# Transformer decoder layer with self-attention, cross-attention and gated LoRA feed-forward

A Trainium2 kernel in raw Bass, and a series of changes to it. Each change is traced through the code, then its result is given.

The kernel places its SBUF buffers at fixed addresses, uses all eight PSUM banks by number, and gives each engine its own instruction stream inside one block. Self-attention runs over NI = 32 groups of four heads: Pool packs split query and key parts, PE transposes and multiplies them, DVE subtracts row maxima, Scalar takes exponentials, and PE forms the values. Cross-attention then runs in XG = 8 rounds of four heads, and the last phase applies gates, a base product, LoRA products and a layer norm to NT = 8 tiles of 128 rows. Weights and activations are split into high and low parts and multiplied in three passes. Named semaphores with running counts order every hand-over between engines, including the reuse of buffers and banks.

## The inputs

The reference program's inputs, by name, type and shape:

~~~text
x: float32 [4, 256, 512]
ctx_4096: float32 [4, 64, 512]
mask_1x1xSxS2_ff0: float32 [1, 1, 256, 64]
L0_attn_qkv_w: float32 [512, 1536]
L0_attn_qkv_b: float32 [1536]
L0_attn_out_w: float32 [512, 512]
L0_attn_out_b: float32 [512]
L0_xattn_q_proj_w: float32 [4096, 512]
L0_xattn_k_proj_w: float32 [1024, 512]
L0_xattn_v_proj_w: float32 [1024, 512]
L0_xattn_o_proj_w: float32 [512, 4096]
L0_xattn_q_norm_w: float32 [128]
L0_xattn_k_norm_w: float32 [128]
L0_ffn_gate_w: float32 [8, 512]
L0_ffn_base_w: float32 [512, 512]
L0_ffn_base_b: float32 [512]
L0_ffn_lora_A: float32 [8, 16, 512]
L0_ffn_lora_B: float32 [8, 512, 16]
~~~

## The kernel

This version passes the check below. Parts that the changes do not touch are left out, as marked.

~~~python
from contextlib import ExitStack
import concourse.bass as bass
from concourse import mybir
ALU = mybir.AluOpType
ACT = mybir.ActivationFunctionType
AX = mybir.AxisListType
F32 = mybir.dt.float32
F32R = mybir.dt.float32r
BF16 = mybir.dt.bfloat16
P = 128
B, SEQ, E = 4, 256, 512
NT = B * SEQ // P
KC = E // P
H, D = 32, 16
HQ = H // 4
NI = B * HQ
XH, XG, XD, XS = 32, 8, 128, 64
XR = XH // XG
NE, R = 8, 16
EPS = 1e-5
MASK_VAL = -66504.0
MASK_A, MASK_B = -1632.0, 163.0
KB = 1024
PASSES = ((0, 0), (0, 1), (1, 0))
assert MASK_A * MASK_B == 4 * MASK_VAL
def decoder_layer(nc, xT, x, ctxT, mask, wqkv, qkvb, wout, outb, wqT, wkT, wvT, woT, qn, kn,
                  gateT, baseT, baseb, loraAT, loraB, rope, ident, causal, order, out):
    with ExitStack() as ctx:
        base_at = 16512
        def at(name, kb, shape, dt):
            return nc.alloc_sbuf_tensor_at(name, shape, dt, offset=base_at + int(kb * KB))
        def sem(name):
            return ctx.enter_context(nc.semaphore(name))
        ps = ctx.enter_context(nc.psum_tensor("ps", [P, 8, 512], F32))
        KTx = at("KTx", 0, [P, XG, B * XS], F32)
        VTx = at("VTx", 8, [P, XG, B * XS], F32)
        c0 = 16
        identf = at("identf", c0, [P, P], F32)
        maskx = at("maskx", c0 + 0.5, [P, 2, XS], F32)
        outbs = at("outbs", c0 + 1, [P, E], F32)
        basebs = at("basebs", c0 + 3, [P, E], F32)
        causb = at("causb", c0 + 5, [P, 2, SEQ], BF16)
        diagb = at("diagb", c0 + 6, [P, P], BF16)
        ropes = at("ropes", c0 + 6.25, [P, 2, 2, D], F32)
        mhalf = at("mhalf", c0 + 6.5625, [P, 8], F32)
        wqn = at("wqn", c0 + 6.625, [P, 1], F32)
        wkn = at("wkn", c0 + 6.6875, [P, 1], F32)
        wqk = at("wqk", c0 + 6.75, [P, 1], F32)
        orders = at("orders", c0 + 6.8125, [P, NE], F32)
        small = at("small", c0 + 7, [P, 256], F32)
        junk = at("junk", 207, [P, P], F32)
# ... lines 52 to 55 left out
        ctxraw = at("ctxraw", 124, [P, KC, B * XS], F32)
        knat = at("knat", 96, [P, 4, 512], F32)
        wraw = at("wraw", 72, [P, 3, KC, 512], F32)
        ws = at("ws", 24, [P, 2, 3, KC, 512], F32R)
        xraw = at("xraw", 120, [P, 2, KC, P], F32)
        xs = at("xs", 132, [P, 2, 2, KC, P], F32R)
        qraw = at("qraw", 96, [P, 2, 512], F32)
        qrot = at("qrot", 100, [P, 2, 512], F32)
        qkvbs = at("qkvbs", 104, [P, 3, 512], F32)
        causf = at("causf", 118, [P, 2, SEQ], F32)
        qk = at("qk", 142, [P, NI, 2, 2, 64], F32)
        vx = at("vx", 174, [P, NI, 2, 4, D], F32)
        att = at("att", 191, [P, NI, 2, 64], F32)
        sb = at("sb", 104, [P, 2, 2, 4, SEQ], F32)
        pts = at("pts", 120, [P, 2, 512], F32)
        pack = at("pack", 84, [P, 2, 2, 4, 64], F32)
        qkt = at("qkt", 128, [P, 2, 2, SEQ], F32R)
        vst = at("vst", 140, [P, 2, 2, 4, 2 * D], F32)
        ot = at("ot", 138, [P, SEQ], F32)
# ... lines 75 to 145 left out
        NCONST = 10
        def over(ap, n):
            return ap.unsqueeze(len(ap.shape)).broadcast_to([*ap.shape, n])
        def heads(ap, n):
            return ap.rearrange("p (a b) -> p a b", a=n)
        def pt_bank(j):
            return (6, 0)[j % 2]
        def vws(b):
            return (vwa, vwb)[b // 2][:, b % 2]
        def f_bank(t):
            return (t + NT // 2) % NT if isinstance(t, int) else t - NT // 2
        def y_bank(c):
            return (7, 4)[c]
        block = ctx.enter_context(nc.Block())
        @block.sync
        def _(sp):
# ... lines 162 to 200 left out
            sp.dma_start(garaw[:, :, NE:], loraAT).then_inc(d_f, 16)
            sp.dma_start(lbs[:], loraB).then_inc(d_f, 16)
            def wq_load(g, j):
                sp.wait_ge(wq_lo, XR * g + j - (XR - 1))
                sp.wait_ge(wq_hi, XR * g + j - (XR - 1))
                sp.dma_start(wqraw[:, j], wqT[XR * g + j]).then_inc(d_wq[j], 16)
            def wx_load(g, j):
                sp.wait_ge(wx_lo, XR * g + j - (XR - 1))
                sp.wait_ge(wx_hi, XR * g + j - (XR - 1))
                sp.dma_start(wxraw[:, j], woT[XR * g + j]).then_inc(d_wx[j], 16)
# ... lines 211 to 230 left out
        def _(pool):
            def minus(hi, lo, raw):
                return nc.gpsimd.tensor_tensor(lo, raw, hi.bitcast(F32), ALU.subtract)
            nc.gpsimd.memset(ones[:], 1.0).then_inc(consts_ready, 1)
            nc.gpsimd.memset(mhalf[:], -0.5).then_inc(consts_ready, 1)
            pool.wait_ge(consts_ready, 2)
            pool.wait_ge(d_ctx, 16)
            pool.wait_ge(ctx_hi, 1)
# ... lines 239 to 243 left out
            for u in range(4):
                pool.wait_ge(k_ms, u + 1)
                nc.gpsimd.tensor_tensor(small[:, 32 + 4 * u:36 + 4 * u], small[:, 16 + 4 * u:20 + 4 * u],
                                        mhalf[:, 0:4], ALU.pow).then_inc(k_r, 1)
            def w_low(n):
                pool.wait_ge(d_w[n], 16)
                pool.wait_ge(w_hi, n + 1)
                minus(ws[:, 0, n], ws[:, 1, n], wraw[:, n]).then_inc(w_lo, 1)
# ... lines 252 to 254 left out
                pool.wait_ge(x_hi, s + 1)
                minus(xs[:, s, 0], xs[:, s, 1], xraw[:, s]).then_inc(x_lo, 1)
            pool.wait_ge(w_lo, 2)
            w_low(2)
            with pool.Fori(1, NT // 2) as u:
                for s in range(2):
                    pool.wait_ge(d_x[s], 16 * u + 16)
                    pool.wait_ge(x_hi, 2 * u + s + 1)
                    minus(xs[:, s, 0], xs[:, s, 1], xraw[:, s]).then_inc(x_lo, 1)
            nc.gpsimd.memset(pack[:], 0.0).then_inc(pack_hi, 1)
            nc.gpsimd.memset(vst[:], 1.0).then_inc(v_ready, 1)
            pool.wait_ge(pack_hi, 1)
            pool.wait_ge(v_ready, 1)
            def pack_qk(i):
                pool.wait_ge(tr_k, i + 1)
                for a in range(2):
                    nat = qk[:, i, :, a, :].rearrange("p c (j d) -> p c j d", j=4)
                    hi = pack[:, a, :, :, 0:D]
                    hi2 = pack[:, a, :, :, (1 + a) * D:(2 + a) * D]
                    lo = pack[:, a, :, :, (2 - a) * D:(3 - a) * D]
                    nc.gpsimd.tensor_copy(hi.bitcast(F32R), nat).then_inc(pack_hi, 1)
                    nc.gpsimd.tensor_copy(hi2.bitcast(F32R), nat).then_inc(pack_hi, 1)
                    pool.wait_ge(pack_hi, 4 * i + 2 * a + 3)
                    pool.sem_inc(pool_passed, 1)
                    nc.gpsimd.tensor_tensor(lo, nat, hi, ALU.subtract).then_inc(packed, 1)
            def v_copy(i, par):
                nc.gpsimd.tensor_copy(vst[:, par, :, :, 0:D], vx[:, i]).then_inc(v_ready, 1)
            pool.wait_ge(rope_done, 2 * 2 + 1)
            pack_qk(0)
            v_copy(0, 0)
            pack_qk(1)
            pool.wait_ge(rope_done, 2 * NT + 1)
            with pool.Fori(1, NI // 2) as u:
                for par in range(2):
                    i = 2 * u + par
                    pack_qk(i)
                    pool.wait_ge(pts_free, 4 * i - 6)
                    v_copy(i - 1, 1 - par)
            pool.wait_ge(pts_free, 4 * NI - 6)
            v_copy(NI - 1, 1)
            def wq_low(h, j):
                pool.wait_ge(wq_hi, h + 1)
                minus(wqs[:, j, 0], wqs[:, j, 1], wqraw[:, j]).then_inc(wq_lo, 1)
            pool.wait_ge(wo_hi, 1)
            minus(wos[:, 0], wos[:, 1], woraw[:]).then_inc(wo_lo, 1)
            wq_low(0, 0)
            wq_low(1, 1)
            with pool.Fori(0, NT // 2) as u:
                for s in range(2):
                    pool.wait_ge(d_xres[s], 16 * u + 16)
                    nc.gpsimd.tensor_tensor(xres[:, s], xres[:, s], outbs[:], ALU.add).then_inc(o_res, 1)
                    pool.wait_ge(o_ve, 2 * u + s + 1)
                    nc.gpsimd.tensor_tensor(small[:, 64 + s:65 + s], small[:, 62 + s:63 + s], mhalf[:, 0:1],
                                            ALU.pow).then_inc(o_rstd, 1)
            def prob_of(j):
                return prob[:, j // 2, :, j % 2, :]
            def query_rms(h):
                pool.wait_ge(n_sb, h + 1)
                nc.gpsimd.tensor_tensor(small[:, 80:88], small[:, 72:80], mhalf[:], ALU.pow).then_inc(n_r, 1)
            def add_mask(h, j):
                p = prob_of(j)
                m = maskx[:].unsqueeze(1).broadcast_to([P, B, 2, XS])
                pool.wait_ge(p_scaled, h + 1)
                nc.gpsimd.tensor_tensor(p.rearrange("p (b c) k -> p b c k", b=B),
                                        p.rearrange("p (b c) k -> p b c k", b=B), m, ALU.add).then_inc(p_masked, 1)
            def less_max(h, j):
                pool.wait_ge(p_max, h + 1)
                nc.gpsimd.tensor_tensor(prob_of(j), prob_of(j), over(small[:, 88:96], XS),
                                        ALU.subtract).then_inc(p_sub, 1)
            def over_sum(h, j):
                pool.wait_ge(p_rec, h + 1)
                nc.gpsimd.tensor_tensor(prob_of(j), prob_of(j), over(small[:, 104:112], XS),
                                        ALU.mult).then_inc(p_norm, 1)
            def wx_low(h, j):
                pool.wait_ge(wx_hi, h + 1)
                minus(wxs[:, j, 0], wxs[:, j, 1], wxraw[:, j]).then_inc(wx_lo, 1)
            def finish(g, more):
                h = XR * g + 3
                less_max(h, 3)
                wx_low(h, 3)
                over_sum(h, 3)
                if more:
                    wq_low(h + 4, 3)
# ... lines 338 to 366 left out
            attend(0, True)
            with pool.Fori(1, XG - 1) as g:
                finish(g - 1, True)
                attend(g, True)
            finish(XG - 2, True)
            attend(XG - 1, False)
            finish(XG - 1, False)
            pool.wait_ge(b_hi, 1)
            minus(gas[:, 0], gas[:, 1], garaw[:]).then_inc(b_lo, 1)
            pool.wait_ge(b_hi, 2)
            minus(bases[:, 0], bases[:, 1], baseraw[:]).then_inc(b_lo, 1)
            with pool.Fori(0, NT // 2) as u:
                for s in range(2):
                    pool.wait_ge(f_ve, 2 * u + s + 1)
                    nc.gpsimd.tensor_tensor(small[:, 162 + s:163 + s], small[:, 160 + s:161 + s], mhalf[:, 0:1],
                                            ALU.pow).then_inc(f_rstd, 1)
                    pool.wait_ge(f_x2, 2 * u + s + 1)
                    nc.gpsimd.tensor_tensor(yacc[:, 2 * u + s], x2c[:, s], basebs[:], ALU.add).then_inc(f_bias, 1)
            with pool.Fori(0, NT // 2) as u:
                for s in range(2):
                    pool.wait_ge(h_ve, 2 * u + s + 1)
                    nc.gpsimd.tensor_tensor(small[:, 182 + s:183 + s], small[:, 180 + s:181 + s], mhalf[:, 0:1],
                                            ALU.pow).then_inc(h_rstd, 1)
        @block.scalar
        def _(act):
            def copy(dst, src):
                return nc.scalar.activation(dst, src, ACT.Copy)
            act.sem_inc(q_free, 2)
            act.sem_inc(g_sb, 2)
            for u in range(4):
                act.wait_ge(k_mm, u + 1)
                for g in range(4):
                    act.wait_ge(k_sq, 4 * u + g)
                    nc.scalar.activation(junk[:], ps[:, u, g * XD:(g + 1) * XD], ACT.Square,
                                         accum_out=small[:, 4 * u + g:4 * u + g + 1]).then_inc(k_sq, 1)
            act.wait_ge(dve_consts, 1)
            for u in range(4):
                act.wait_ge(k_tr, u + 1)
                n, t = u // 2, u % 2
                nc.scalar.activation(KTx[:, 4 * n:4 * n + 4, t * P:(t + 1) * P], heads(ps[:, 4 + u % 2, :], 4),
                                     ACT.Copy, scale=wqk[:, 0:1]).then_inc(k_done, 1)
            def q_out(i):
                act.wait_ge(tr_q, i + 1)
                copy(qkt[:, 0].rearrange("p a b -> p (a b)"), ps[:, 0, :]).then_inc(qt_ready, 1)
            def k_out(i):
                act.wait_ge(tr_k, i + 2)
                copy(qkt[:, 1].rearrange("p a b -> p (a b)"), ps[:, 1, :]).then_inc(kt_ready, 1)
            def pt_out(i, k_next):
                for f in range(4):
                    act.wait_ge(pt_mm, 4 * i + f + 1)
                    act.wait_ge(pts_free, 4 * i + f + 1)
                    copy(pts[:, f % 2], ps[:, pt_bank(f), :]).then_inc(pt_sb, 1)
                    if f == 1 and k_next:
                        k_out(i + 2)
            def exps(i, par, c):
                act.wait_ge(s_free, 2 * i + c + 3)
                nc.scalar.activation(sb[:, par, c], sb[:, par, c], ACT.Exp, scale=0.25).then_inc(s_exp, 1)
            def ot_out(i, first=False):
                act.wait_ge(pts_free, 4 * i + 6)
                if not first:
                    act.wait_ge(ob_mm, i)
                copy(ot[:], ps[:, 7, 0:SEQ]).then_inc(ot_sb, 1)
            def a_copies(u, s):
                act.wait_ge(o_norm, HQ * (u + 1))
                copy(heads(attc[:, s], HQ), att[:, bass.ds(u * HQ, HQ), s, :]).then_inc(a_copy, 1)
            def a_parts(u, s):
                t = 2 * u + s
                act.wait_ge(a_tr, t + 1)
                copy(aT[:, s, 0], heads(ps[:, 2 + s, :], 4)).then_inc(a_hi, 1)
            def x1_parts(u, s):
                t = 2 * u + s
                act.wait_ge(x1_tr, t + 1)
                copy(x1T[:, 0, :, bass.ds(t * P, P)], heads(ps[:, 6 + s, :], 4)).then_inc(x1_hi, 1)
                copy(yacc[:, t], x1c[:, s]).then_inc(y_init, 1)
            act.sem_inc(y_init, 2)
            q_out(0)
            k_out(0)
            q_out(1)
            k_out(1)
            exps(0, 0, 0)
            exps(0, 0, 1)
            q_out(2)
            pt_out(0, True)
            exps(1, 1, 0)
            ot_out(0, True)
            exps(1, 1, 1)
            with act.Fori(1, NI // 2 - 1) as u:
                for par in range(2):
                    i = 2 * u + par
                    q_out(i + 1)
                    pt_out(i - 1, True)
                    exps(i, par, 0)
                    ot_out(i - 1)
                    exps(i, par, 1)
            for i in (NI - 2, NI - 1):
                if i < NI - 1:
                    q_out(i + 1)
                pt_out(i - 1, i < NI - 1)
                exps(i, i % 2, 0)
                ot_out(i - 1)
                exps(i, i % 2, 1)
                a_copies(0, i % 2)
            pt_out(NI - 1, False)
            a_parts(0, 0)
            ot_out(NI - 1)
            act.wait_ge(a_tr, 1)
            a_copies(1, 0)
            a_parts(0, 1)
            with act.Fori(1, NT // 2 - 1) as u:
                act.wait_ge(a_tr, 2 * u)
                a_copies(u, 1)
                a_parts(u, 0)
# ... lines 479 to 490 left out
            def q_parts(g, j, nh):
                act.wait_ge(q_mm, 8 * g + 2 * j + nh + 1)
                sl = slice(nh * 512, nh * 512 + 512)
                nc.scalar.activation(sq[:, j % 2, sl], ps[:, nh, :], ACT.Square)
                copy(qT[:, j % 2, sl], ps[:, nh, :]).then_inc(q_free, 1)
            def xt_high(g, k):
                act.wait_ge(xt_mm, 4 * g + k + 1)
                copy(pT[:, 0, k // 2, 4 * (k % 2):4 * (k % 2) + 4, :], heads(ps[:, 4, :], 4)).then_inc(xt_hi, 1)
            def norm_row(g, j):
                act.wait_ge(n_mm, XR * g + j + 1)
                copy(nrow[:], ps[:, 3, 0:SEQ]).then_inc(n_row, 1)
            def vw_high(g, n):
                act.wait_ge(vw_mm, 8 * g + n + 2)
# ... lines 504 to 508 left out
            def exp_of(g, j):
                act.wait_ge(p_sub, XR * g + j + 1)
                p = prob[:, j // 2, :, j % 2, :]
                nc.scalar.activation(p, p, ACT.Exp).then_inc(p_exp, 1)
            def z_high(g):
                act.wait_ge(vw_mm, 8 * g + 1)
                copy(vsp[:, 0], VTx[:, g, :]).then_inc(z_hi, 1)
# ... lines 516 to 578 left out
            def x2_parts(t, s):
                act.wait_ge(f_tr, t + 1)
                copy(x2T[:, 0, :, bass.ds(t * P, P)], heads(ps[:, s, :], 4)).then_inc(f_hi, 1)
            def gates_out(t, s):
                act.wait_ge(g_mm, t + 1)
                copy(gl[:, t], ps[:, 2 + s, 0:NE + P]).then_inc(g_sb, 1)
# ... lines 585 to 592 left out
            act.wait_ge(r_step, 8)
            nc.scalar.activation(wts[:, 2], wts[:, 2], ACT.Exp).then_inc(r_exp, 1)
            for n in range(2):
                act.wait_ge(l_tr, n + 1)
                copy(lowT[:, 4 * n:4 * n + 4], heads(ps[:, 2 + n, :], 4)).then_inc(l_sb, 1)
            def sum_out(t, s):
                act.wait_ge(l_mm, t + 1)
                act.wait_ge(h_out, t + 1)
                copy(fo[:, s], ps[:, f_bank(t), :]).then_inc(h_sum, 1)
            for t in range(NT // 2):
                sum_out(t, t % 2)
# ... lines 604 to 607 left out
        def _(dve):
            tt = nc.vector.tensor_tensor
            def high(hi, raw):
                return nc.vector.tensor_copy(hi, raw)
            def stats(src, at6, at2, step, n):
                nc.vector.bn_stats(small[:, at6:at6 + 6], src).then_inc(step, 1)
                dve.wait_ge(step, n + 1)
                dve.sem_inc(dve_passed, 1)
                nc.vector.bn_aggr(small[:, at2:at2 + 2], small[:, at6:at6 + 6]).then_inc(step, 1)
                dve.wait_ge(step, n + 2)
            dve.sem_inc(qkv_free, 6)
# ... lines 619 to 626 left out
            def kv_high(n):
                dve.wait_ge(d_kv[n], 16)
                high(kvs[:, n % 2, 0], kvraw[:, n]).then_inc(kv_hi, 1)
            def key_ms(u):
                dve.wait_ge(k_sq, 4 * u + 4)
                nc.vector.tensor_scalar(small[:, 16 + 4 * u:20 + 4 * u], small[:, 4 * u:4 * u + 4], 1.0 / XD, EPS,
                                        ALU.mult, ALU.add).then_inc(k_ms, 1)
            def key_scale(u):
                dve.wait_ge(k_r, u + 1)
                tt(heads(knat[:, u], 4), heads(ps[:, u, :], 4), over(small[:, 32 + 4 * u:36 + 4 * u], XD),
                   ALU.mult).then_inc(k_nat, 1)
            def kv_low(n):
                dve.wait_ge(kv_hi, n + 1)
                dve.wait_ge(kv_lo, n)
                tt(kvs[:, n % 2, 1], kvraw[:, n], kvs[:, n % 2, 0].bitcast(F32), ALU.subtract).then_inc(kv_lo, 1)
            def value_out(v):
                dve.wait_ge(v_mm, v + 1)
                nc.vector.tensor_copy(VTx[:, 2 * v:2 * v + 2], heads(ps[:, 6 + v % 2, :], 2)).then_inc(v_done, 1)
            def w_high(n):
                dve.wait_ge(d_w[n], 16)
                high(ws[:, 0, n], wraw[:, n]).then_inc(w_hi, 1)
            def x_high(u, s):
                dve.wait_ge(d_x[s], 16 * u + 16)
                high(xs[:, s, 0], xraw[:, s]).then_inc(x_hi, 1)
# ... lines 651 to 678 left out
            value_out(3)
            nc.vector.tensor_copy(causb[:], causf[:]).then_inc(dve_consts, 1)
            nc.vector.tensor_scalar(diagb[:], identf[:], MASK_A, None, ALU.mult).then_inc(dve_consts, 1)
            dve.wait_ge(kv_lo, 4)
            def project(u, s, more):
                t = 2 * u + s
                dve.wait_ge(rope_done, 2 * t + 1)
                for n in range(2):
                    dve.wait_ge(qkv_mm, 3 * t + n + 1)
                    tt(qraw[:, n], ps[:, 3 * s + n, :], qkvbs[:, n], ALU.add).then_inc(qkv_free, 1)
                dve.wait_ge(qkv_mm, 3 * t + 3)
                tt(vx[:, bass.ds(u * HQ, HQ), s, :, 0:D],
                   ps[:, 3 * s + 2, :].rearrange("p (a j d) -> p a j d", a=HQ, j=4),
                   qkvbs[:, 2].rearrange("p (a j d) -> p a j d", a=HQ, j=4), ALU.add).then_inc(qkv_free, 1)
                dve.wait_ge(qkv_free, 3 * t + 8)
                raw = qraw[:].rearrange("p n (h d) -> p (n h) d", d=D)
                rot = qrot[:].rearrange("p n (h d) -> p (n h) d", d=D)
                for a in range(2):
                    half = slice((1 - a) * D // 2, (2 - a) * D // 2)
                    own = slice(a * D // 2, (a + 1) * D // 2)
                    sin = ropes[:, s, 1, own].unsqueeze(1).broadcast_to([P, 2 * H, D // 2])
                    tt(rot[:, :, own], raw[:, :, half], sin, ALU.mult).then_inc(rope_step, 1)
                dve.wait_ge(rope_step, 4 * t + 2)
                for n in range(2):
# ... lines 703 to 706 left out
                for n in range(2):
                    tt(qk[:, bass.ds(u * HQ, HQ), s, n, :], heads(qraw[:, n], HQ), heads(qrot[:, n], HQ),
                       ALU.add).then_inc(rope_done, 1)
                if more:
                    x_high(u + 1, s)
# ... lines 712 to 717 left out
            def top_of(c):
                return heads(small[:, 112 + 4 * c:116 + 4 * c], 2)
            def scores_of(c):
                return ps[:, 2 + 2 * c:4 + 2 * c, :].rearrange("p r (j k) -> p r j k", j=2)
            def score_max(i, c):
                dve.wait_ge(s_mm, 2 * i + c + 1)
                nc.vector.tensor_reduce(top_of(c), scores_of(c), AX.X, ALU.max).then_inc(s_max, 1)
            def less_max(i, par, c):
                dve.wait_ge(s_max, 2 * i + c + 1)
                tt(sb[:, par, c].rearrange("p (j r) k -> p r j k", r=2), scores_of(c), over(top_of(c), SEQ),
                   ALU.subtract).then_inc(s_free, 1)
            out_of = ps[:, 7, SEQ:].rearrange("p (h d) -> p h d", d=2 * D)
            def sum_over(i):
                dve.wait_ge(ob_mm, i + 1)
                nc.vector.reciprocal(small[:, 120:128], out_of[:, :, D]).then_inc(o_rec, 1)
            def norm_out(i):
                dve.wait_ge(o_rec, i + 1)
                tt(att[:, i].rearrange("p c (j d) -> p (c j) d", d=D), out_of[:, :, 0:D], over(small[:, 120:128], D),
                   ALU.mult).then_inc(o_norm, 1)
            def quad(i, par, norm=True):
                score_max(i, 0)
                if norm:
                    sum_over(i - 2)
                less_max(i, par, 0)
                if norm:
                    norm_out(i - 2)
                score_max(i, 1)
                less_max(i, par, 1)
            quad(0, 0, False)
            quad(1, 1, False)
            with dve.Fori(1, NI // 2 - 1) as u:
                for par in range(2):
                    quad(2 * u + par, par)
            dve.wait_ge(d_wo, 16)
# ... lines 752 to 756 left out
            def wq_high(g, j):
                dve.wait_ge(d_wq[j], 16 * g + 16)
                high(wqs[:, j, 0], wqraw[:, j]).then_inc(wq_hi, 1)
# ... lines 760 to 763 left out
            def a_low(t, s):
                dve.wait_ge(a_hi, t + 1)
                tt(aT[:, s, 1], heads(ps[:, 2 + s, :], 4), aT[:, s, 0].bitcast(F32), ALU.subtract).then_inc(a_lo, 1)
            def x1_low(t, s):
                dve.wait_ge(x1_hi, t + 1)
                own = bass.ds(t * P, P)
                tt(x1T[:, 1, :, own], heads(ps[:, 6 + s, :], 4), x1T[:, 0, :, own].bitcast(F32),
                   ALU.subtract).then_inc(x1_free, 1)
            def layer1(t, s):
                dve.wait_ge(o_mm, t + 1)
                dve.wait_ge(o_res, t + 1)
                tt(ro[:, s], ps[:, 4 + s, :], xres[:, s], ALU.add).then_inc(o_sum, 1)
                dve.wait_ge(o_sum, t + 1)
                stats(ro[:, s], 128 + 6 * s, 140 + 2 * s, o_stat, 2 * t)
                nc.vector.tensor_scalar(small[:, 62 + s:63 + s], small[:, 141 + 2 * s:142 + 2 * s], EPS, None,
                                        ALU.add).then_inc(o_ve, 1)
                dve.wait_ge(o_rstd, t + 1)
                dve.wait_ge(y_init, t + 1)
                nc.vector.tensor_scalar(x1c[:, s], ro[:, s], small[:, 140 + 2 * s:141 + 2 * s],
                                        small[:, 64 + s:65 + s], ALU.subtract, ALU.mult).then_inc(x1_done, 1)
            a_low(0, 0)
            sum_over(NI - 1)
# ... lines 786 to 798 left out
            def wx_high(g, j):
                dve.wait_ge(d_wx[j], 16 * g + 16)
                high(wxs[:, j, 0], wxraw[:, j]).then_inc(wx_hi, 1)
            def mean_square(g, j):
                dve.wait_ge(n_tr, XR * g + j + 1)
                sums = ps[:, 3, SEQ:].rearrange("p (c b e) -> p b c e", c=2, b=B)[:, :, :, 0]
                nc.vector.tensor_scalar(small[:, 72:80].rearrange("p (b c) -> p b c", b=B), sums, 1.0 / XD, EPS,
                                        ALU.mult, ALU.add).then_inc(n_sb, 1)
            def scores_out(g, j):
                dve.wait_ge(sx_mm, XR * g + j + 1)
                dve.wait_ge(n_r, XR * g + j + 1)
                tt(prob[:, j // 2, :, j % 2, :], heads(ps[:, 2, :], 8), over(small[:, 80:88], XS), ALU.mult
                   ).then_inc(p_scaled, 1)
            def row_max(g, j):
                dve.wait_ge(p_masked, XR * g + j + 1)
                nc.vector.tensor_reduce(small[:, 88:96], prob[:, j // 2, :, j % 2, :], AX.X, ALU.max
                                        ).then_inc(p_max, 1)
            def row_sum(g, j):
                dve.wait_ge(p_exp, XR * g + j + 1)
                nc.vector.tensor_reduce(small[:, 96:104], prob[:, j // 2, :, j % 2, :], AX.X, ALU.add
                                        ).then_inc(p_sum, 1)
                dve.wait_ge(p_sum, XR * g + j + 1)
                nc.vector.reciprocal(small[:, 104:112], small[:, 96:104]).then_inc(p_rec, 1)
            def xt_low(g, k):
                dve.wait_ge(xt_hi, 4 * g + k + 1)
                own = slice(4 * (k % 2), 4 * (k % 2) + 4)
                tt(pT[:, 1, k // 2, own, :], heads(ps[:, 4, :], 4), pT[:, 0, k // 2, own, :].bitcast(F32),
                   ALU.subtract).then_inc(xt_lo, 1)
# ... lines 827 to 834 left out
            def y_sum(g, b, c):
                dve.wait_ge(y_mm, 8 * g + 2 * b + c + 1)
                tt(yacc[:, 2 * b + c], ps[:, y_bank(c), :], yacc[:, 2 * b + c], ALU.add).then_inc(y_add, 1)
            def next_wq(g, j):
                dve.wait_ge(q_mm, 8 * g + 2 * j + 2)
                wq_high(g + 1, j)
# ... lines 841 to 925 left out
            def layer2a(t, s):
                dve.wait_ge(y_add, 8 * (XG - 1) + t + 3)
                stats(yacc[:, t], 144 + 6 * s, 156 + 2 * s, f_stat, 2 * t)
                nc.vector.tensor_scalar(small[:, 160 + s:161 + s], small[:, 157 + 2 * s:158 + 2 * s], EPS, None,
                                        ALU.add).then_inc(f_ve, 1)
            def layer2b(t, s, first=False):
                dve.wait_ge(f_rstd, t + 1)
                if not first:
                    dve.wait_ge(f_bias, t - 1)
                nc.vector.tensor_scalar(x2c[:, s], yacc[:, t], small[:, 156 + 2 * s:157 + 2 * s],
                                        small[:, 162 + s:163 + s], ALU.subtract, ALU.mult).then_inc(f_x2, 1)
            def x2_low(t, s):
                dve.wait_ge(f_hi, t + 1)
                own = bass.ds(t * P, P)
                tt(x2T[:, 1, :, own], heads(ps[:, s, :], 4), x2T[:, 0, :, own].bitcast(F32), ALU.subtract
                   ).then_inc(f_lo, 1)
# ... lines 942 to 978 left out
            def then(ins):
                ins.then_inc(r_step, 1)
                steps[0] += 1
                dve.wait_ge(r_step, steps[0])
# ... lines 983 to 1007 left out
            def layer3a(t, s):
                dve.wait_ge(h_sum, t + 1)
                stats(fo[:, s], 168 + 6 * s, 184 + 2 * s, h_stat, 2 * t)
                nc.vector.tensor_scalar(small[:, 180 + s:181 + s], small[:, 185 + 2 * s:186 + 2 * s], EPS, None,
                                        ALU.add).then_inc(h_ve, 1)
            def layer3b(u, s, first=False):
                dve.wait_ge(h_rstd, 2 * u + s + 1)
                if not first:
                    dve.wait_ge(d_out[s], 16 * u)
                nc.vector.tensor_scalar(fout[:, s], fo[:, s], small[:, 184 + 2 * s:185 + 2 * s],
                                        small[:, 182 + s:183 + s], ALU.subtract, ALU.mult).then_inc(h_out, 1)
            layer3a(0, 0)
            layer3a(1, 1)
# ... lines 1021 to 1032 left out
        def _(pe):
            mm = nc.tensor.matmul
            def product(dst, left, right):
                n = [(k, a, b) for k in range(KC) for a, b in PASSES]
                for at_, (k, a, b) in enumerate(n):
                    last = mm(dst, left(a, k), right(b, k), start=at_ == 0, stop=at_ == len(n) - 1)
                return last
            def turn(dst, src):
                return nc.tensor.transpose(dst, src, identf[:])
# ... lines 1042 to 1077 left out
            def turn_att(t, s):
                pe.wait_ge(a_copy, t + 1)
                for k in range(KC):
                    last = turn(ps[:, 2 + s, k * P:(k + 1) * P], attc[:, s, k * P:(k + 1) * P])
                last.then_inc(a_tr, 1)
            def out_product(t, s):
                pe.wait_ge(a_lo, t + 1)
                product(ps[:, 4 + s, :], lambda a, k: aT[:, s, a, k, :], lambda b, k: wos[:, b, k, :]
                        ).then_inc(o_mm, 1)
            def turn_x1(t, s):
# ... lines 1088 to 1091 left out
                last.then_inc(x1_tr, 1)
            def turn_qk(i):
                pe.wait_ge(packed, 2 * i + 2)
                for a, done in ((0, tr_q), (1, tr_k)):
                    for p in range(2):
                        for c in range(2):
                            last = turn(ps[:, a, (2 * p + c) * P:(2 * p + c + 1) * P],
                                        pack[:, a, c, 2 * p:2 * p + 2, :].rearrange("p j d -> p (j d)"))
                    last.then_inc(done, 1)
            def scores(i, c):
                pe.wait_ge(qt_ready, i + 1)
                pe.wait_ge(kt_ready, i + 1)
                pe.wait_ge(s_free, 2 * i + c + 1)
                for r in range(2):
                    mm(heads(ps[:, 2 + 2 * c + r, :], 2), diagb[:],
                       causb[:, c, :].unsqueeze(1).broadcast_to([P, 2, SEQ]), start=True, stop=False)
                for j in range(4):
                    own = slice(64 * (j % 2), 64 * (j % 2) + 3 * D)
                    last = mm(ps[:, 2 + 2 * c + j % 2, (j // 2) * SEQ:(j // 2 + 1) * SEQ],
                              qkt[own, 0, j // 2, c * P:(c + 1) * P], qkt[own, 1, j // 2, :],
                              start=False, stop=j >= 2)
                last.then_inc(s_mm, 1)
            def values(i, par, first=False, last_two=False):
                def pv(j):
                    pe.wait_ge(pt_sb, 4 * i + j + 1)
                    for kc in range(2):
                        last = mm(ps[32 * j:32 * j + 2 * D, 7, 0:SEQ], vst[:, par, kc, j, :],
                                  pts[:, j % 2, kc * SEQ:(kc + 1) * SEQ], start=kc == 0, stop=kc == 1)
                    last.then_inc(pts_free, 1)
                pe.wait_ge(s_exp, 2 * i + 2)
                for j in range(4):
                    if j == 1:
                        pe.wait_ge(qt_ready, NI if last_two else i + 3)
                    elif j:
                        pe.wait_ge(pt_sb, 4 * i + j - 1)
                    for kc in range(2):
                        for c in range(2):
                            last = turn(ps[:, pt_bank(j), (2 * kc + c) * P:(2 * kc + c + 1) * P],
                                        sb[:, par, c, j, kc * P:(kc + 1) * P])
                    last.then_inc(pt_mm, 1)
                    if j == 1:
                        pe.wait_ge(v_ready, i + 2)
                        if not first:
                            pe.wait_ge(o_norm, i)
                    if j == 3 and not last_two:
                        scores(i + 2, 0)
                    if j:
                        pv(j - 1)
                pv(3)
            def turn_out(i):
                pe.wait_ge(ot_sb, i + 1)
                for c in range(2):
                    last = turn(ps[:, 7, SEQ + c * P:SEQ + (c + 1) * P], ot[:, c * P:(c + 1) * P])
                last.then_inc(ob_mm, 1)
# ... lines 1146 to 1150 left out
            turn_qk(1)
            scores(1, 0)
            scores(1, 1)
            turn_qk(2)
            values(0, 0, True)
            with pe.Fori(1, NI // 2 - 1) as u:
                for par in range(2):
                    i = 2 * u + par
                    scores(i, 1)
                    turn_out(i - 2)
                    turn_qk(i + 1)
                    values(i - 1, 1 - par)
            scores(NI - 2, 1)
            turn_out(NI - 4)
            turn_qk(NI - 1)
            values(NI - 3, 1)
            scores(NI - 1, 1)
            turn_out(NI - 3)
            values(NI - 2, 0, last_two=True)
            turn_out(NI - 2)
            turn_att(0, 0)
            turn_att(1, 1)
            values(NI - 1, 1, last_two=True)
            def queries(g, j, nh):
                pe.wait_ge(wq_lo, XR * g + j + 1)
                pe.wait_ge(q_free, 8 * g + 2 * j + nh + 1)
                product(ps[:, nh, :], lambda a, k: wqs[:, j, a, k, :],
                        lambda b, k: x1T[:, b, k, nh * 512:(nh + 1) * 512]).then_inc(q_mm, 1)
# ... lines 1179 to 1286 left out
            pe.wait_ge(x1_free, NT + 2)
            pe.wait_ge(consts_ready, 2)
            group(0, True, False)
            with pe.Fori(1, XG) as g:
# ... lines 1291 to 1307 left out
            def turn_x2(t, s):
                pe.wait_ge(f_x2, t + 1)
                for k in range(KC):
                    last = turn(ps[:, s, k * P:(k + 1) * P], x2c[:, s, k * P:(k + 1) * P])
                last.then_inc(f_tr, 1)
            def x2_of(t):
                return lambda a, k: x2T[:, a, k, t * P:(t + 1) * P]
            def gates(t):
                pe.wait_ge(f_lo, t + 1)
                pe.wait_ge(g_sb, t + 1)
                product(ps[:, 2 + t % 2, 0:NE + P], x2_of(t), lambda b, k: gas[:, b, k, :]).then_inc(g_mm, 1)
            def base(t):
                n = [(k, a, b) for k in range(KC) for a, b in PASSES]
                for i, (k, a, b) in enumerate(n):
                    mm(ps[:, f_bank(t), :], x2_of(t)(a, k), bases[:, b, k, :], start=i == 0, stop=False)
            def lora(t):
                pe.wait_ge(l_sb, t // 4 + 1)
                mm(ps[:, f_bank(t), :], lowT[:, t], lbs[:], start=False, stop=False)
                mm(ps[:, f_bank(t), :], identf[:], yacc[:, t], start=False, stop=True).then_inc(l_mm, 1)
            turn_x2(0, 0)
            turn_x2(1, 1)
            pe.wait_ge(b_lo, 2)
            for t in range(NT):
                gates(t)
                if t < NT - 2:
                    turn_x2(t + 2, t % 2)
                if 1 <= t <= 4:
                    base(t - 1)
            base(4)
            base(5)
            pe.wait_ge(l_low, 1)
            pe.wait_ge(g_sb, NT + 2)
            for n in range(2):
                for t in range(4):
                    last = turn(ps[:, 2 + n, t * P:(t + 1) * P], lowm[:, 4 * n + t])
                last.then_inc(l_tr, 1)
            pe.wait_ge(d_f, 64)
            pe.wait_ge(f_bias, NT)
            for t in range(4):
                lora(t)
            lora(4)
            lora(5)
            for t in range(6, NT):
                base(t)
                lora(t)
def tables(np):
    half = D // 2
    freq = (1.0 / np.float32(10000.0) ** (np.arange(half, dtype=np.float32) / np.float32(half))).astype(np.float32)
    ang = np.arange(SEQ, dtype=np.float32)[:, None] * freq[None, :]
    cos, sin = np.cos(ang), np.sin(ang)
    rope = np.stack([np.concatenate([cos, cos], -1), np.concatenate([-sin, sin], -1)], 1)
    rope = rope.reshape(2, P, 2, D).transpose(1, 0, 2, 3)
    query = np.arange(SEQ).reshape(2, P).T[:, :, None]
    causal = MASK_B * (np.arange(SEQ)[None, None, :] > query)
    return {"rope": rope, "ident": np.eye(P), "causal": causal, "order": np.arange(NE, 0, -1)}
def kernel(x, ctx_4096, mask_1x1xSxS2_ff0, L0_attn_qkv_w, L0_attn_qkv_b, L0_attn_out_w, L0_attn_out_b,
           L0_xattn_q_proj_w, L0_xattn_k_proj_w, L0_xattn_v_proj_w, L0_xattn_o_proj_w, L0_xattn_q_norm_w,
           L0_xattn_k_norm_w, L0_ffn_gate_w, L0_ffn_base_w, L0_ffn_base_b, L0_ffn_lora_A, L0_ffn_lora_B):
    import numpy as np
    import concourse.bacc as bacc
    from concourse.bass_utils import run_bass_kernel_spmd
    def chunks(w):
        return np.asarray(w).reshape(w.shape[0], -1, P).transpose(2, 1, 0)
    kw = np.asarray(L0_xattn_k_proj_w).reshape(2, 512, KC, P).transpose(0, 3, 2, 1)
    vw = np.asarray(L0_xattn_v_proj_w).reshape(2, 512, KC, P).transpose(0, 3, 2, 1)
    a = {
        "xT": np.asarray(x).reshape(NT, P, KC, P).transpose(0, 3, 2, 1),
        "x": np.asarray(x).reshape(NT, P, E),
        "ctxT": chunks(np.asarray(ctx_4096).reshape(B * XS, E)),
        "mask": np.asarray(mask_1x1xSxS2_ff0).reshape(SEQ, XS),
        "wqkv": L0_attn_qkv_w, "qkvb": L0_attn_qkv_b, "wout": L0_attn_out_w, "outb": L0_attn_out_b,
        "wqT": np.asarray(L0_xattn_q_proj_w).reshape(XH, XD, KC, P).transpose(0, 3, 2, 1),
        "wkT": kw, "wvT": vw,
        "woT": np.asarray(L0_xattn_o_proj_w).reshape(E, XH, XD).transpose(1, 2, 0),
        "qn": np.asarray(L0_xattn_q_norm_w).reshape(P, 1), "kn": np.asarray(L0_xattn_k_norm_w).reshape(P, 1),
        "gateT": chunks(L0_ffn_gate_w), "baseT": chunks(L0_ffn_base_w), "baseb": L0_ffn_base_b,
        "loraAT": chunks(np.asarray(L0_ffn_lora_A).reshape(NE * R, E)),
        "loraB": np.asarray(L0_ffn_lora_B).transpose(0, 2, 1).reshape(NE * R, E),
    }
    for name, table in tables(np).items():
        a[name] = np.asarray(table, np.float32)
    nc = bacc.Bacc("TRN2", target_bir_lowering=False, num_devices=1)
    arrays, aps = {}, {}
    for name, v in a.items():
        v = np.ascontiguousarray(v)
        arrays[f"in_{name}"] = v
        aps[name] = nc.dram_tensor(f"in_{name}", v.shape, mybir.dt.from_np(v.dtype), kind="ExternalInput").ap()
    aps["out"] = nc.dram_tensor("out_y", (NT, P, E), F32, kind="ExternalOutput").ap()
    decoder_layer(nc, **aps)
    r = run_bass_kernel_spmd(nc, [arrays], core_ids=[0])
    return r.results[0]["out_y"].reshape(B, SEQ, E)
~~~

## The check

Each version is built for the chip and then run in the instruction-level simulator with its race detector on. The run must end, and the outputs must be finite and agree with the reference within bounds. A version can fail by a data race (a PSUM bank conflict among them), a semaphore race, a deadlock, NaN or inf, wrong values, a read of memory that it has not written, or a refusal by the build. The simulator fills memory that was never written with NaN and refuses most reads of bytes that still belong to an earlier tile.

## Change 1, to the kernel above

~~~diff
--- before.py
+++ after.py
@@ -261,8 +261,12 @@
                     pool.wait_ge(d_x[s], 16 * u + 16)
                     pool.wait_ge(x_hi, 2 * u + s + 1)
                     minus(xs[:, s, 0], xs[:, s, 1], xraw[:, s]).then_inc(x_lo, 1)
-            nc.gpsimd.memset(pack[:], 0.0).then_inc(pack_hi, 1)
+            nc.gpsimd.memset(pack[:], 0.0).then_inc(consts_ready, 1)
+            pool.wait_ge(consts_ready, 3)
+            nc.gpsimd.memset(pack[:, 0, 0, :, 3 * D], MASK_A).then_inc(consts_ready, 1)
+            nc.gpsimd.memset(pack[:, 1, 1, :, 3 * D], MASK_B).then_inc(pack_hi, 1)
             nc.gpsimd.memset(vst[:], 1.0).then_inc(v_ready, 1)
+            pool.wait_ge(consts_ready, 4)
             pool.wait_ge(pack_hi, 1)
             pool.wait_ge(v_ready, 1)
             def pack_qk(i):
@@ -288,9 +292,9 @@
                 for par in range(2):
                     i = 2 * u + par
                     pack_qk(i)
-                    pool.wait_ge(pts_free, 4 * i - 6)
+                    pool.wait_ge(pts_free, 4 * i - 4)
                     v_copy(i - 1, 1 - par)
-            pool.wait_ge(pts_free, 4 * NI - 6)
+            pool.wait_ge(pts_free, 4 * NI - 4)
             v_copy(NI - 1, 1)
             def wq_low(h, j):
                 pool.wait_ge(wq_hi, h + 1)
~~~

The change writes MASK_A and MASK_B into column 3 * D of two parts of pack after its memset, and raises the pts_free counts that v_copy waits for by two. Two things are to be checked: whether the new column leaves the scores and the pack_hi counts in pack_qk as they were, and whether values(i - 2) can bring pts_free to 4 * i - 4 before v_copy(i - 1) runs.

`memset(pack[:], 0.0)` raises `consts_ready` to 3, and both column writes follow the wait for 3. `pack_qk` writes columns 0 to 47 of each 64, so column 48 keeps its value, and `turn_qk` carries it into rows 48 and 112. `scores` takes `own = slice(64 * (j % 2), 64 * (j % 2) + 3 * D)`, rows 0 to 47 or 64 to 111, so no product reads it. The MASK_B memset gives `pack_hi` its one starting count, and the first wait in `pack_qk`, for 3, is that one plus two copies.

`ot_out(0)` waits for `pts_free` 6 ahead of `pt_out(1)`, and only `values(0)` can have added four by then, so the count starts at two or more. `pv(0)` and `pv(1)` of `values(i - 2)` therefore reach 2 + 4(i - 2) + 2 = 4i - 4. They need `v_ready` at i, which `v_copy(i - 2)` gave, and `qt_ready` at i + 1, from `q_out(i)`. Its input, `pack_qk(i)`, precedes the Pool wait. No step needs `v_copy(i - 1)`, so the loop advances. For the wait after the loop, at i = NI, `values(NI - 2)` asks for `qt_ready` NI instead, from `q_out(NI - 1)`.

Verdict: it passes the check.

Result: the version passed the check.

## Change 2, on top of change 1

~~~diff
--- before.py
+++ after.py
@@ -39,7 +39,7 @@
         maskx = at("maskx", c0 + 0.5, [P, 2, XS], F32)
         outbs = at("outbs", c0 + 1, [P, E], F32)
         basebs = at("basebs", c0 + 3, [P, E], F32)
-        causb = at("causb", c0 + 5, [P, 2, SEQ], BF16)
+        causb = at("causb", c0 + 5, [P, P], BF16)
         diagb = at("diagb", c0 + 6, [P, P], BF16)
         ropes = at("ropes", c0 + 6.25, [P, 2, 2, D], F32)
         mhalf = at("mhalf", c0 + 6.5625, [P, 8], F32)
@@ -62,7 +62,7 @@
         qraw = at("qraw", 96, [P, 2, 512], F32)
         qrot = at("qrot", 100, [P, 2, 512], F32)
         qkvbs = at("qkvbs", 104, [P, 3, 512], F32)
-        causf = at("causf", 118, [P, 2, SEQ], F32)
+        causf = at("causf", 118, [P, P], F32)
         qk = at("qk", 142, [P, NI, 2, 2, 64], F32)
         vx = at("vx", 174, [P, NI, 2, 4, D], F32)
         att = at("att", 191, [P, NI, 2, 64], F32)
@@ -292,9 +292,9 @@
                 for par in range(2):
                     i = 2 * u + par
                     pack_qk(i)
-                    pool.wait_ge(pts_free, 4 * i - 4)
+                    pool.wait_ge(pts_free, 4 * i - 6)
                     v_copy(i - 1, 1 - par)
-            pool.wait_ge(pts_free, 4 * NI - 4)
+            pool.wait_ge(pts_free, 4 * NI - 6)
             v_copy(NI - 1, 1)
             def wq_low(h, j):
                 pool.wait_ge(wq_hi, h + 1)
@@ -1106,14 +1106,13 @@
                 pe.wait_ge(qt_ready, i + 1)
                 pe.wait_ge(kt_ready, i + 1)
                 pe.wait_ge(s_free, 2 * i + c + 1)
+                for j in range(4):
+                    own = slice(64 * (j % 2), 64 * (j % 2) + 3 * D + 1)
+                    mm(ps[:, 2 + 2 * c + j % 2, (j // 2) * SEQ:(j // 2 + 1) * SEQ],
+                       qkt[own, 0, j // 2, c * P:(c + 1) * P], qkt[own, 1, j // 2, :], start=j < 2, stop=False)
                 for r in range(2):
-                    mm(heads(ps[:, 2 + 2 * c + r, :], 2), diagb[:],
-                       causb[:, c, :].unsqueeze(1).broadcast_to([P, 2, SEQ]), start=True, stop=False)
-                for j in range(4):
-                    own = slice(64 * (j % 2), 64 * (j % 2) + 3 * D)
-                    last = mm(ps[:, 2 + 2 * c + j % 2, (j // 2) * SEQ:(j // 2 + 1) * SEQ],
-                              qkt[own, 0, j // 2, c * P:(c + 1) * P], qkt[own, 1, j // 2, :],
-                              start=False, stop=j >= 2)
+                    last = mm(heads(ps[:, 2 + 2 * c + r, :], 2)[:, :, c * P:(c + 1) * P], diagb[:],
+                              causb[:].unsqueeze(1).broadcast_to([P, 2, P]), start=False, stop=True)
                 last.then_inc(s_mm, 1)
             def values(i, par, first=False, last_two=False):
                 def pv(j):
@@ -1324,21 +1323,28 @@
                 n = [(k, a, b) for k in range(KC) for a, b in PASSES]
                 for i, (k, a, b) in enumerate(n):
                     mm(ps[:, f_bank(t), :], x2_of(t)(a, k), bases[:, b, k, :], start=i == 0, stop=False)
+            def residual(t):
+                pe.wait_ge(f_bias, t + 1)
+                mm(ps[:, f_bank(t), :], identf[:], yacc[:, t], start=False, stop=False)
             def lora(t):
                 pe.wait_ge(l_sb, t // 4 + 1)
-                mm(ps[:, f_bank(t), :], lowT[:, t], lbs[:], start=False, stop=False)
-                mm(ps[:, f_bank(t), :], identf[:], yacc[:, t], start=False, stop=True).then_inc(l_mm, 1)
+                mm(ps[:, f_bank(t), :], lowT[:, t], lbs[:], start=False, stop=True).then_inc(l_mm, 1)
             turn_x2(0, 0)
             turn_x2(1, 1)
-            pe.wait_ge(b_lo, 2)
+            pe.wait_ge(b_lo, 1)
             for t in range(NT):
                 gates(t)
                 if t < NT - 2:
                     turn_x2(t + 2, t % 2)
+                if t == 1:
+                    pe.wait_ge(b_lo, 2)
                 if 1 <= t <= 4:
                     base(t - 1)
-            base(4)
-            base(5)
+            for t in (4, 5):
+                base(t)
+                residual(t)
+            for t in range(4):
+                residual(t)
             pe.wait_ge(l_low, 1)
             pe.wait_ge(g_sb, NT + 2)
             for n in range(2):
@@ -1346,13 +1352,11 @@
                     last = turn(ps[:, 2 + n, t * P:(t + 1) * P], lowm[:, 4 * n + t])
                 last.then_inc(l_tr, 1)
             pe.wait_ge(d_f, 64)
-            pe.wait_ge(f_bias, NT)
-            for t in range(4):
+            for t in range(6):
                 lora(t)
-            lora(4)
-            lora(5)
             for t in range(6, NT):
                 base(t)
+                residual(t)
                 lora(t)
 def tables(np):
     half = D // 2
@@ -1361,8 +1365,7 @@
     cos, sin = np.cos(ang), np.sin(ang)
     rope = np.stack([np.concatenate([cos, cos], -1), np.concatenate([-sin, sin], -1)], 1)
     rope = rope.reshape(2, P, 2, D).transpose(1, 0, 2, 3)
-    query = np.arange(SEQ).reshape(2, P).T[:, :, None]
-    causal = MASK_B * (np.arange(SEQ)[None, None, :] > query)
+    causal = MASK_B * (np.arange(P)[None, :] > np.arange(P)[:, None])
     return {"rope": rope, "ident": np.eye(P), "causal": causal, "order": np.arange(NE, 0, -1)}
 def kernel(x, ctx_4096, mask_1x1xSxS2_ff0, L0_attn_qkv_w, L0_attn_qkv_b, L0_attn_out_w, L0_attn_out_b,
            L0_xattn_q_proj_w, L0_xattn_k_proj_w, L0_xattn_v_proj_w, L0_xattn_o_proj_w, L0_xattn_q_norm_w,
~~~

The change masks with a row of qkt plus one triangular causb block, restores the earlier pts_free counts, and splits residual from lora. Two things are to be checked: whether the score products with start=j < 2 and the diagonal products leave each score bank correctly summed and masked, and whether each f_bank(t) receives base, residual and lora once, after b_lo and f_bias allow it.

Row 48 of `qkt` holds MASK_A for queries 0 to 127 and MASK_B for keys 128 to 255, and zero elsewhere. With 3 * D + 1 = 49 rows, the product adds 4 * MASK_VAL exactly where c is 0 and the key is in the second block. The diagonal product adds the same value where key exceeds query, in columns `c * P:(c + 1) * P` of both halves. In each score bank the j < 2 product has `start`, clears the bank's written-bits and fills columns 0 to 255. The next, without `start`, finds clear bits in columns 256 to 511 and overwrites, as the Trainium skill's PSUM page states. The diagonal then accumulates, and the last one raises `s_mm`.

`b_lo` 1 covers `gas`, and `b_lo` 2 is awaited at t == 1, before `base(0)`. Tiles 0 to 3 get base, residual, lora; tiles 4 and 5 likewise; the last loop calls all three for 6 and 7. `residual(t)` waits for `f_bias` t + 1, and all eight `f_x2` precede it through `turn_x2`. Each bank is complete when `l_mm` counts it.

Verdict: it passes the check.

Result: the version passed the check.

## Change 3, to the kernel above

~~~diff
--- before.py
+++ after.py
@@ -1320,13 +1320,15 @@
                 n = [(k, a, b) for k in range(KC) for a, b in PASSES]
                 for i, (k, a, b) in enumerate(n):
                     mm(ps[:, f_bank(t), :], x2_of(t)(a, k), bases[:, b, k, :], start=i == 0, stop=False)
+            def residual(t):
+                pe.wait_ge(f_bias, t + 1)
+                mm(ps[:, f_bank(t), :], identf[:], yacc[:, t], start=False, stop=False)
             def lora(t):
                 pe.wait_ge(l_sb, t // 4 + 1)
-                mm(ps[:, f_bank(t), :], lowT[:, t], lbs[:], start=False, stop=False)
-                mm(ps[:, f_bank(t), :], identf[:], yacc[:, t], start=False, stop=True).then_inc(l_mm, 1)
+                mm(ps[:, f_bank(t), :], lowT[:, t], lbs[:], start=False, stop=True).then_inc(l_mm, 1)
             turn_x2(0, 0)
             turn_x2(1, 1)
-            pe.wait_ge(b_lo, 2)
+            pe.wait_ge(b_lo, 1)
             for t in range(NT):
                 gates(t)
                 if t < NT - 2:
~~~

The change takes the yacc product out of lora, defines residual to hold it, and lowers the b_lo count awaited before the gates from two to one. Two things are to be checked: whether each f_bank(t) has yacc[:, t] added before l_mm counts it, and whether base(t) reads bases only after the second b_lo increment.

`residual(t)` holds the product of `identf` and `yacc[:, t]`, and `lora` keeps only `mm(ps[:, f_bank(t), :], lowT[:, t], lbs[:], start=False, stop=True)`. PE's stream calls `turn_x2`, `gates`, `base`, the `lowm` transposes and `lora`; `residual` is defined and never called. `pe.wait_ge(f_bias, NT)` still waits for Pool to finish `yacc`, and then none of the eight banks takes it in. `l_mm` counts each bank with base and LoRA sums alone.

For `bases`, Pool issues the subtraction before the loop whose first power raises `f_rstd`. The skill's GPSIMD page says a core starts its next instruction when its share of the last is finished, and a power completes when all eight cores are done. `f_rstd` leads through `layer2b`, `f_x2` and `turn_x2(0, 0)` to `base(0)`, so `bases` is filled before it is read, though the second increment is not awaited.

The first place decides. `yacc` carries the normalised `x2c` plus `basebs`. `layer3a` and `layer3b` normalise sums that lack it, so all eight output tiles are wrong.

Verdict: it gives wrong values.

Result: the version gave wrong values.

~~~text
output 0 (4, 256, 512): relative error 1.071e+00 (under 2e-2 is asked for); farthest at (2, 204, 390): 3.031611442565918 for -2.1712446212768555
~~~

## Change 4, on top of change 2

~~~diff
--- before.py
+++ after.py
@@ -377,15 +377,19 @@
             finish(XG - 1, False)
             pool.wait_ge(b_hi, 1)
             minus(gas[:, 0], gas[:, 1], garaw[:]).then_inc(b_lo, 1)
+            def layer2(t, s):
+                pool.wait_ge(f_ve, t + 1)
+                nc.gpsimd.tensor_tensor(small[:, 162 + s:163 + s], small[:, 160 + s:161 + s], mhalf[:, 0:1],
+                                        ALU.pow).then_inc(f_rstd, 1)
+                pool.wait_ge(f_x2, t + 1)
+                nc.gpsimd.tensor_tensor(yacc[:, t], x2c[:, s], basebs[:], ALU.add).then_inc(f_bias, 1)
+            layer2(0, 0)
+            layer2(1, 1)
             pool.wait_ge(b_hi, 2)
             minus(bases[:, 0], bases[:, 1], baseraw[:]).then_inc(b_lo, 1)
-            with pool.Fori(0, NT // 2) as u:
+            with pool.Fori(1, NT // 2) as u:
                 for s in range(2):
-                    pool.wait_ge(f_ve, 2 * u + s + 1)
-                    nc.gpsimd.tensor_tensor(small[:, 162 + s:163 + s], small[:, 160 + s:161 + s], mhalf[:, 0:1],
-                                            ALU.pow).then_inc(f_rstd, 1)
-                    pool.wait_ge(f_x2, 2 * u + s + 1)
-                    nc.gpsimd.tensor_tensor(yacc[:, 2 * u + s], x2c[:, s], basebs[:], ALU.add).then_inc(f_bias, 1)
+                    layer2(2 * u + s, s)
             with pool.Fori(0, NT // 2) as u:
                 for s in range(2):
                     pool.wait_ge(h_ve, 2 * u + s + 1)
~~~

The change moves the Pool work of layer 2 for tiles 0 and 1 ahead of the b_hi wait and the subtraction that fills bases. Two things are to be checked: whether Pool reaches the second b_lo without needing anything that PE issues after waiting for it, and whether f_bias still counts tiles in order, so that residual(t) reads a finished yacc[:, t].

PE waits for `b_lo` 2 at t == 1, after `gates(1)` and `turn_x2(3, 1)`. Pool's path to that increment now holds `f_ve` 1 and 2, `f_x2` 1 and 2, and `b_hi` 2. `layer2a` and `layer2b` give the first four on DVE from `y_add` and from `f_rstd`, which `layer2` raises itself. `turn_x2(1, 1)`, which needs `f_x2` 2, stands ahead of both `b_lo` waits. The version it starts from awaits `b_hi` 2 before its first `f_rstd`, so that count needs no `turn_x2` or gate. Tiles 2 and 3, which PE needs for `turn_x2(2, 0)` and `turn_x2(3, 1)`, follow the subtraction on Pool, so no circle forms.

`layer2` adds one to `f_bias` per call: tiles 0 and 1, then u = 1 to 3 gives 2 to 7, eight in ascending order. The add into `yacc[:, t]` carries count t + 1, and `residual(t)` waits for t + 1. Even `residual(4)`, called first, waits for 5. By then `turn_x2(7, 1)` has passed `f_x2` 8, so Pool needs nothing more from PE for `f_bias`, and every tile read is finished.

Verdict: it passes the check.

Result: the version passed the check.
